# A change to a kernel

A Trainium2 kernel in raw Bass for eight cores. Each change is traced through the code before it is run; then its result is given, and at the end why.

## The inputs

From the reference program:

~~~python
kernel_name = 'mk_cond_resid_d2_seqx_r8_51d876'
~~~

The reference program's inputs, by name, type and shape, before any split over the cores:

~~~text
x: float32 [8, 128, 256]
cond_2048: float32 [8, 256]
L0_cond_Wq: float32 [128, 128]
L0_cond_Wo: float32 [128, 128]
L1_cond_ada_w: float32 [256, 1536]
L1_cond_ada_b: float32 [1536]
L1_cond_qkv_w: float32 [256, 6144]
L1_cond_qkv_b: float32 [6144]
L1_cond_out_w: float32 [2048, 256]
L1_cond_out_b: float32 [256]
L1_cond_ffn_w1: float32 [256, 1024]
L1_cond_ffn_b1: float32 [1024]
L1_cond_ffn_w2: float32 [1024, 256]
L1_cond_ffn_b2: float32 [256]
~~~

## The kernel

This version passes the check below. Parts that the changes do not touch are left out, as marked.

~~~python
from contextlib import ExitStack
import concourse.bass as bass
from concourse import mybir
F32 = mybir.dt.float32
F32R = mybir.dt.float32r
ALU = mybir.AluOpType
ACT = mybir.ActivationFunctionType
AX = mybir.AxisListType
P = 128
CORES = 8
T = 256
D = 128
NH0, DK = 8, 16
NH1, DH = 16, 128
DIM, INNER, MLP = T, NH1 * DH, 4 * T
KT = DIM // P
# ... lines 17 to 26 stand in the diff
MB = MLP // P
RAW = 4
AT = 4
# ... lines 30 to 56 stand in the diff
            return ctx.enter_context(nc.sbuf_tensor(name, shape, dt))
        semaphores = {}
        def s(name):
# ... lines 60 to 72 stand in the diff
        mod_b = sb("mod_b", [P, 8])
        gate_bc = sb("gate_bc", [P, 2, DIM])
        gate_bias = sb("gate_bias", [P, 2, DIM])
        minus_half = sb("minus_half", [P, 1])
        stats = sb("stats", [P, 2, 6])
# ... lines 78 to 110 stand in the diff
        wv_l = sb("wv_l", [P, GROUPS, KT, HPG * DH], F32R)
        wo_h = sb("wo_h", [P, GROUPS, HPG, DIM], F32R)
        wo_l = sb("wo_l", [P, GROUPS, HPG, DIM], F32R)
        x1_h = sb("x1_h", [P, KT, D], F32R)
        x1_l = sb("x1_l", [P, KT, D], F32R)
        qk = sb("qk", [P, 2, 4, D])
        v_sb = sb("v_sb", [P, 2, HPG * DH])
        nmax1 = sb("nmax1", [P, 2, 2])
        nmax1_s = sb("nmax1_s", [P, 2, 2])
        sum1 = sb("sum1", [P, 2, 2])
        inv1 = sb("inv1", [P, 2, 2])
        x2 = sb("x2", [P, DIM])
# ... lines 123 to 148 stand in the diff
        bank_t, bank_o = (banks[5], banks[0]), banks[7]
        bank_a = [banks[6]] * (PAIRS - 2) + [banks[1], banks[2]]
        bank_x2 = banks[3:5]
        bank_h = [banks[i] for i in (0, 1, 2, 5)]
        bank_f = banks[6]
# ... lines 154 to 162 left out
        def ln_rstd(pool, l):
            pool.wait_ge(s(f"ln_moments{l}"), 1)
            pool.tensor_scalar(var_eps[:, l:l + 1], moments[:, l, 1:2], LN_EPS, None, ALU.add).then_inc(s(f"ln_eps{l}"), 1)
# ... lines 166 to 168 left out
        def ln_normal(dve, l, src):
            dve.wait_ge(s(f"ln_rstd{l}"), 1)
            dve.tensor_scalar(xn[:, :], src[:, :], moments[:, l, 0:1], rstd[:, l:l + 1],
                              ALU.subtract, ALU.mult).then_inc(s(f"ln_normal{l}"), 1)
        def ln_turn(pe, l, bank):
            pe.wait_ge(s(f"ln_normal{l}"), 1)
            for k in range(KT):
                pe.transpose(bank[k][:, 0:P], xn[:, k * P:(k + 1) * P], ident[:, :]).then_inc(s(f"ln_turned{l}"), 1)
        def ln_modulate_act(act, l, bank, dst):
            act.wait_ge(s("modulation"), l + 1)
            act.wait_ge(s(f"ln_turned{l}"), 1)
            act.activation(dst[:, 0, :], bank[0][:, 0:P], ACT.Identity, bias=mod[:, 4 * l:4 * l + 1],
                           scale=mod[:, 4 * l + 2:4 * l + 3]).then_inc(s(f"ln_modulated{l}"), 1)
        def ln_modulate_dve(dve, l, bank, dst):
            dve.wait_ge(s("modulation"), l + 1)
            dve.wait_ge(s(f"ln_turned{l}"), 2)
            dve.tensor_scalar(dst[:, 1, :], bank[1][:, 0:P], mod[:, 4 * l + 3:4 * l + 4], mod[:, 4 * l + 1:4 * l + 2],
                              ALU.mult, ALU.add).then_inc(s(f"ln_modulated{l}"), 1)
# ... lines 187 to 192 left out
        def _(sp):
            def load_qk(p):
                sp.dma_start(wqk[:, p, :, :, :].rearrange("p k w n -> p (k w n)"), w_qk[p])\
                  .then_inc(s(f"ld_qk{p}"), 16)
            def load_chunk(i):
                if i >= RAW:
# ... lines 199 to 208 stand in the diff
            sp.dma_start(w_o[:, :, :, :], wo_t).then_inc(s("ld_w_o"), 16)
            load_qk(0)
            load_chunk(1)
            sp.dma_start(rows_bc[:, :], rows.partition_broadcast(P)).then_inc(s("ld_rows"), 16)
# ... lines 213 to 215 left out
            load_qk(2)
            load_chunk(4)
            for p in range(3, PAIRS):
                load_qk(p)
# ... lines 220 to 246 stand in the diff
            for l in range(2):
                last = pool.tensor_scalar(mod_b[:, 4 * l:4 * l + 4], tab[:, ADA_B + 6 * l:ADA_B + 6 * l + 4], 1.0, 0.0,
                                          ALU.mult, ALU.add)
            last.then_inc(s("mod_b_copied"), 1)
# ... lines 251 to 265 stand in the diff
                hi, lo = (t[:, g, :, :].rearrange("p a n -> p (a n)") for t in (hi, lo))
                pool.wait_ge(s(f"ld_chunk{i}"), 16)
                if what == "o":
                    whole = raw[:, i % RAW, :].rearrange("p (j n) -> p j n", j=HPG)
                    pool.tensor_tensor(whole, whole, gate_bc[:, 0, :].unsqueeze(1).to_broadcast([P, HPG, DIM]), ALU.mult)\
                        .then_inc(s("weights_gated"), 1)
                    pool.wait_ge(s("weights_gated"), g + 1)
                pool.tensor_scalar(hi, raw[:, i % RAW, :], 1.0, 0.0, ALU.mult, ALU.add).then_inc(s("weights_high"), 1)
                pool.wait_ge(s("weights_high"), i + 1)
                pool.tensor_tensor(lo, raw[:, i % RAW, :], hi.bitcast(F32), ALU.subtract)\
# ... lines 276 to 279 left out
            pool.wait_ge(s("gates_read"), 1)
            pool.wait_ge(s("ld_rows"), 16)
            pool.tensor_tensor(gate_bc[:, :, :].rearrange("p g n -> p (g n)"), gate_bc[:, :, :].rearrange("p g n -> p (g n)"),
                               rows_bc[:, GATE_ROWS:GATE_ROWS + 2 * DIM], ALU.add).then_inc(s("gates"), 1)
            pool.wait_ge(s("gates"), 1)
            for i in range(3, len(CHUNKS)):
                split(i)
            for i in range(SPLIT_MB // 2):
# ... lines 288 to 291 left out
                pool.tensor_scalar(w2_h[:, two, :], w2[:, two, :], 1.0, 0.0, ALU.mult, ALU.add).then_inc(s("w2_high"), 1)
                pool.wait_ge(s("w2_high"), i + 1)
                pool.tensor_tensor(w2_l[:, two, :], w2[:, two, :], w2_h[:, two, :].bitcast(F32), ALU.subtract)\
                    .then_inc(s("w2_split"), 1)
            ln_rstd(pool, 1)
            pool.wait_ge(s("x_base"), 1)
            pool.tensor_tensor(x_base[:, :], x_base[:, :], x2[:, :], ALU.add).then_inc(s("x_base"), 1)
        @blk.tensor
        def _(pe):
# ... lines 301 to 352 stand in the diff
                    for k in range(KT):
                        mm = pe.matmul(bank_mod[l][:, i:i + 1], ada[:, k, col * P:(col + 1) * P], temb[:, k:k + 1],
                                       start=(k == 0), stop=(k == KT - 1))
                mm.then_inc(s("modulation_products"), 1)
            def gates(k):
                if k == 0:
                    pe.wait_ge(s("temb_wide"), 1)
                pe.matmul(bank_gates[:, :].rearrange("p (g n) -> p g n", g=2), temb_wide[:, k, :],
                          ada[:, k, :].rearrange("p (h g n) -> p h g n", h=2, g=3)[:, :, 2, :],
                          start=(k == 0), stop=(k == KT - 1)).then_inc(s("gate_products"), 1)
            def weigh(bank, a, k, columns):
                for half in range(2):
                    for j in range(4):
                        h = 4 * a + j
                        mm = pe.matmul(bank[32 * j:32 * j + 32, 0:P], columns(k, h, half),
# ... lines 368 to 385 stand in the diff
            def project(a):
# ... lines 387 to 443 stand in the diff
                    pe.wait_ge(s("qk_biased"), p - 1)
                for w in range(4):
                    for k in range(KT):
                        mm = pe.matmul(bank_qk[p % 2][:, w * D:(w + 1) * D], wqk[:, p, k, w, :], x1[:, k, :],
                                       start=(k == 0), stop=(k == KT - 1))
                mm.then_inc(s("qk_products"), 1)
            def project_v(g):
# ... lines 451 to 456 stand in the diff
                    mm = three(pe, bank_v[:, :], x1_h[:, k, :], x1_l[:, k, :], wv_h[:, g, k, :], wv_l[:, g, k, :],
                               k == 0, k == KT - 1)
                mm.then_inc(s("v_products"), 1)
            def scores(p):
# ... lines 461 to 463 left out
                for a in range(2):
                    mm = pe.matmul(bank_s[p % 2][:, a * D:(a + 1) * D], qk[:, p % 2, 2 * a, :], qk[:, p % 2, 2 * a + 1, :],
                                   start=True, stop=True)
                mm.then_inc(s("scores"), 1)
            def turn(p):
                pe.wait_ge(s("probs"), p + 1)
                if 1 <= p < PAIRS - 1:
                    pe.wait_ge(s("probs_t"), p)
                for a in range(2):
                    mm = pe.transpose(bank_t[p // (PAIRS - 1)][:, a * D:(a + 1) * D], prob[:, p % 2, a, :], ident[:, :])
                mm.then_inc(s("probs_turned"), 1)
# ... lines 475 to 483 stand in the diff
                    mm = pe.matmul(bank_a[p][:, a * D:(a + 1) * D], v_sb[:, (p // 2) % 2, j * DH:(j + 1) * DH],
                                   prob_t[:, p % 2, a * D:(a + 1) * D], start=True, stop=True)
                mm.then_inc(s("attended"), 1)
            def out_project(p):
# ... lines 488 to 490 left out
                for a in range(2):
                    j = 2 * (p % 2) + a
                    if p < PAIRS - 1:
                        mm = three(pe, bank_o[:, 0:DIM], at_h[:, p % AT, a, :], at_l[:, p % AT, a, :],
                                   wo_h[:, p // 2, j, :], wo_l[:, p // 2, j, :], p == 0 and a == 0, False)
                    else:
                        mm = pe.matmul(bank_o[:, 0:DIM], at_last[:, a, :], last_w_o[:, j, :], start=False, stop=(a == 1))
                mm.then_inc(s("out_products"), 1)
            pe.wait_ge(s("ln_modulated0"), KT)
# ... lines 500 to 504 left out
            for p in range(PAIRS - 2):
# ... lines 506 to 513 left out
            turn(PAIRS - 2)
            out_project(PAIRS - 5)
            attend(PAIRS - 2)
            out_project(PAIRS - 4)
            turn(PAIRS - 1)
            out_project(PAIRS - 3)
            attend(PAIRS - 1)
# ... lines 521 to 529 stand in the diff
                    pe.wait_ge(s("ld_w1"), 16)
                if m >= len(bank_h):
                    pe.wait_ge(s("hidden"), m - len(bank_h) + 1)
                for k in range(KT):
                    mm = pe.matmul(bank_h[m % len(bank_h)][:, 0:D], w1[:, k, m * P:(m + 1) * P], x2_t[:, k, :],
                                   start=(k == 0), stop=(k == KT - 1))
                mm.then_inc(s("hidden_products"), 1)
            def ffn_out(m):
                start, stop = m == 0, m == MB - 1
                if m < SPLIT_MB:
                    pe.wait_ge(s("w2_split"), m // 2 + 1)
                    pe.wait_ge(s("hidden_low"), m + 1)
                    three(pe, bank_f[:, 0:DIM], hidden_h[:, m, :], hidden_l[:, m, :], w2_h[:, m, :], w2_l[:, m, :],
                          start, stop)
                else:
                    pe.wait_ge(s("w2_gated"), m // 2 + 1)
                    pe.wait_ge(s("hidden"), m + 1)
                    mm = pe.matmul(bank_f[:, 0:DIM], hidden[:, m, :], w2[:, m, :], start=start, stop=stop)
                if m == MB - 1:
                    mm.then_inc(s("ffn_products"), 1)
            for m in range(3):
                ffn_in(m)
            for m in range(MB):
                if m + 3 < MB:
                    ffn_in(m + 3)
# ... lines 555 to 574 stand in the diff
                act.wait_ge(s("value_columns_zeroed"), 1)
                v = bank_values[:, 0:2 * P].rearrange("p (k h e) -> p k h e", k=2, h=NH0)
                for half in range(2):
                    for k in range(2):
                        last = act.activation(v_cols[:, k, :, half, 16 * half:16 * half + 16], v[:, k, :, :], ACT.Copy)
                last.then_inc(s("value_columns"), 1)
# ... lines 581 to 592 stand in the diff
                    act.wait_ge(s("out_products"), p - AT + 1)
                for a in range(2):
                    h = 2 * p + a
                    last = act.activation(at_h[:, p % AT, a, :], bank_a[p][:, a * D:(a + 1) * D], ACT.Identity,
                                          bias=qkv_b[:, 2 * NH1 + h:2 * NH1 + h + 1], scale=1.0)
                last.then_inc(s("attention_high"), 1)
            def softmax_exp(p):
# ... lines 600 to 603 left out
                for a in range(2):
                    last = act.activation(prob[:, p % 2, a, :], bank_s[p % 2][:, a * D:(a + 1) * D], ACT.Exp,
                                          bias=nmax1_s[:, p % 2, a:a + 1], scale=SCALE1, accum_out=sum1[:, p % 2, a:a + 1])
                last.then_inc(s("exps1"), 1)
            def values_out(g):
# ... lines 609 to 611 left out
                act.activation(v_sb[:, g % 2, :], bank_v[:, :], ACT.Copy).then_inc(s("v_read"), 1)
            def probs_out(p):
# ... lines 614 to 616 left out
                act.activation(prob_t[:, p % 2, :], bank_t[p // (PAIRS - 1)][:, 0:2 * D], ACT.Copy).then_inc(s("probs_t"), 1)
# ... lines 618 to 620 left out
            for p in range(PAIRS - 2):
# ... lines 622 to 625 left out
                if p == PAIRS - 3:
                    probs_out(PAIRS - 2)
                softmax_exp(p + 2)
            attention_high(PAIRS - 2)
            probs_out(PAIRS - 1)
            act.activation(warm[:, 1:2], nmax1_s[:, 0, 0:1], ACT.Gelu)
            ln_modulate_act(act, 1, bank_x2, x2_t)
            for m in range(MB):
                act.wait_ge(s("hidden_products"), m + 1)
                act.activation(hidden[:, m, :], bank_h[m % len(bank_h)][:, 0:D], ACT.Gelu,
# ... lines 636 to 679 stand in the diff
                dve.reciprocal(inv_sum0[:, a, :], bank_sums[a][:, 0:P]).then_inc(s("inverse_sums"), 1)
                dve.wait_ge(s("inverse_sums"), a + 1)
                dve.wait_ge(s("weighed"), a + 1)
                dve.tensor_tensor(context0[:, a, :], bank_context[a][:, 0:P], inv_sum0[:, a, :], ALU.mult)\
                   .then_inc(s("normalised"), 1)
            def modulation(l):
                dve.wait_ge(s("modulation_products"), l + 1)
                if l == 0:
# ... lines 688 to 712 stand in the diff
            dve.tensor_tensor(xm[:, :], bank_out0[:, 0:T], x_in[:, :], ALU.add).then_inc(s("layer0_out"), 1)
            ln_moments(dve, 0, xm, s("layer0_out"))
            ln_normal(dve, 0, xm)
            modulation(0)
            ln_modulate_dve(dve, 0, bank_x1, x1)
            dve.wait_ge(s("x1_high"), 1)
            dve.tensor_tensor(x1_l[:, :, :], x1[:, :, :], x1_h[:, :, :].bitcast(F32), ALU.subtract)\
               .then_inc(s("x1_low"), 1)
            def qk_biased(p):
# ... lines 722 to 724 left out
                bias = qkv_b[:, 0:2 * NH1].rearrange("p (w h) -> p h w", w=2)[:, 2 * p:2 * p + 2, :]
                dve.tensor_tensor(qk[:, p % 2, :, :].rearrange("p (a w) n -> p a w n", a=2),
                                  bank_qk[p % 2][:, :].rearrange("p (a w n) -> p a w n", a=2, w=2),
                                  bias.unsqueeze(3).to_broadcast([P, 2, 2, D]), ALU.add).then_inc(s("qk_biased"), 1)
            def softmax_max(p):
                dve.wait_ge(s("scores"), p + 1)
                dve.tensor_reduce(nmax1[:, p % 2, :], bank_s[p % 2][:, 0:2 * D].rearrange("p (a t) -> p a t", a=2),
                                  AX.X, ALU.max, negate=True).then_inc(s("row_max1"), 1)
# ... lines 733 to 735 left out
                dve.tensor_scalar(nmax1_s[:, p % 2, :], nmax1[:, p % 2, :], SCALE1, None, ALU.mult)\
                   .then_inc(s("row_max_scaled1"), 1)
            def softmax_divide(p):
# ... lines 739 to 741 left out
                dve.tensor_tensor(prob[:, p % 2, :, :], prob[:, p % 2, :, :],
                                  inv1[:, p % 2, :].unsqueeze(2).to_broadcast([P, 2, D]), ALU.mult)\
                   .then_inc(s("probs"), 1)
            def attention_low(p):
                dve.wait_ge(s("attention_high"), p + 1)
                for a in range(2):
                    h = 2 * p + a
                    last = dve.scalar_tensor_tensor(out=at_l[:, p % AT, a, :], in0=bank_a[p][:, a * D:(a + 1) * D],
# ... lines 750 to 752 left out
            def attention_whole(p):
                dve.wait_ge(s("attended"), p + 1)
                dve.tensor_tensor(at_last[:, :, :], bank_a[p][:, 0:2 * D].rearrange("p (a n) -> p a n", a=2),
                                  qkv_b[:, 2 * NH1 + 2 * p:2 * NH1 + 2 * p + 2].unsqueeze(2).to_broadcast([P, 2, D]),
                                  ALU.add).then_inc(s("attention_low"), 1)
# ... lines 758 to 764 left out
            def gate_biases():
                dve.wait_ge(s("gates"), 1)
# ... lines 767 to 769 left out
            def gate_w2(i):
                if i == 0:
                    dve.wait_ge(s("ld_w2"), 16)
                two = slice(2 * i, 2 * i + 2)
                dve.tensor_tensor(w2[:, two, :], w2[:, two, :], gate_bc[:, 1, :].unsqueeze(1).to_broadcast([P, 2, DIM]),
                                  ALU.mult).then_inc(s("w2_gated"), 1)
            def residuals():
                dve.wait_ge(s("gate_bias"), 1)
                dve.tensor_tensor(x_gate[:, :], xm[:, :], gate_bias[:, 0, :], ALU.add).then_inc(s("x_gate"), 1)
                dve.tensor_tensor(x_base[:, :], xm[:, :], gate_bias[:, 1, :], ALU.add).then_inc(s("x_base"), 1)
            for p in range(PAIRS - 2):
# ... lines 781 to 784 left out
                elif p <= MB // 2:
# ... lines 786 to 791 left out
            attention_low(PAIRS - 2)
            attention_whole(PAIRS - 1)
            dve.wait_ge(s("out_products"), PAIRS)
            dve.wait_ge(s("x_gate"), 1)
            dve.tensor_tensor(x2[:, :], bank_o[:, 0:DIM], x_gate[:, :], ALU.add).then_inc(s("attention_out"), 1)
# ... lines 797 to 799 left out
            ln_modulate_dve(dve, 1, bank_x2, x2_t)
            for m in range(SPLIT_MB):
                dve.wait_ge(s("hidden"), m + 1)
                dve.tensor_copy(hidden_h[:, m, :], hidden[:, m, :]).then_inc(s("hidden_high"), 1)
                dve.wait_ge(s("hidden_high"), m + 1)
                dve.tensor_tensor(hidden_l[:, m, :], hidden[:, m, :], hidden_h[:, m, :].bitcast(F32), ALU.subtract)\
                   .then_inc(s("hidden_low"), 1)
            dve.wait_ge(s("ffn_products"), 1)
            dve.wait_ge(s("x_base"), 2)
            dve.tensor_tensor(result[:, :], bank_f[:, 0:DIM], x_base[:, :], ALU.add).then_inc(s("result"), 1)
def lay_out(inputs):
    import numpy as np
    c = np.ascontiguousarray
# ... lines 813 to 820 stand in the diff
    qkv = i["L1_cond_qkv_w"].reshape(KT, P, 3, NH1, DH)
    w_qk = qkv[:, :, 0:2].reshape(KT, P, 2, PAIRS, 2, DH).transpose(3, 1, 0, 4, 2, 5).reshape(PAIRS, P, KT * 4 * DH)
# ... lines 823 to 829 stand in the diff
        "w_2": c(i["L1_cond_ffn_w2"].reshape(MB, P, DIM).transpose(1, 0, 2).reshape(P, MB * DIM)),
        "rows": np.concatenate([i["L1_cond_ada_b"][2 * DIM:3 * DIM], i["L1_cond_ada_b"][5 * DIM:6 * DIM],
                                i["L1_cond_out_b"], i["L1_cond_ffn_b2"]]),
# ... lines 833 to 842 stand in the diff
    import concourse.bacc as bacc
    from concourse.bass_utils import run_bass_kernel_spmd
    nc = bacc.Bacc("TRN2", target_bir_lowering=False, num_devices=CORES)
    cores = lay_out(inputs)
    aps = {n: nc.dram_tensor(n + "_dram", a.shape, mybir.dt.from_np(a.dtype), kind="ExternalInput").ap()
           for n, a in cores[0].items()}
    aps["out"] = nc.dram_tensor("out_dram", (D, DIM), F32, kind="ExternalOutput").ap()
    build_program(nc, **aps)
    result = run_bass_kernel_spmd(nc, [{n + "_dram": a for n, a in core.items()} for core in cores],
                                  core_ids=list(range(CORES)))
    return np.stack([result.results[b]["out_dram"] for b in range(CORES)])
~~~

## The check

Each version is built for the chip and then run in the instruction-level simulator with its race detector on. The run must end, and the outputs must be finite and agree with the reference within bounds. A version can fail by a data race, a semaphore race, a deadlock, NaN or inf, wrong values, a read of memory that it has not written, or a refusal by the build. The simulator fills memory that was never written with NaN and refuses most reads of bytes that still belong to an earlier tile. The race detector takes semaphore waits and drains, with what follows from them, as order. Queue order serves between TensorE's matmuls and transposes, except in the row-tile case below; on another engine it does not order a compute instruction's write after an earlier compute instruction's read, whatever the distance. It also counts as data races, when nothing orders them, two engines on one PSUM bank and 32-partition quadrant, reads included; two matmuls from different row tiles of one tiling mode into one bank and quadrant; and two Pool instructions in which different Q7 cores both read or both write the same 16 partitions, the cores being counted from each operand's start partition. A wait on an engine's compute instruction covers its earlier compute instructions. Most reads of SBUF or PSUM bytes last written under another tensor's name are refused, padding included.

## Change 1, to the kernel above

~~~diff
--- before.py
+++ after.py
@@ -17,10 +17,11 @@
 NEG = 1e30
 LN_EPS = 1e-6
 SCALE1 = float(DH) ** -0.5
-HEAD_ROWS = 64
-MASK_ROW = 3 * DK
-MAX_ROW = MASK_ROW + 3
-HEAD_PAIRS = NH0 // 2
+HEAD_ROWS = 32
+MASK_ROW = DK
+MAX_ROW = DK + 1
+TILES = 2
+TILE_HEADS = NH0 // TILES
 PAIRS = NH1 // 2
 HPG = 4
 GROUPS = NH1 // HPG
@@ -30,27 +31,22 @@
 W2_AFTER = 3
 V_STEPS = (0, 3, 5)
 SPLIT_MB = MB - 2
-BUSY = (8, 2, 2, 1, 1, 3, 1, 4, 3)
-ROLES, TEMB, ADA_B, QKV_B, B1 = 0, 7, 9, 21, 69
-TABLE = 77
+BUSY = (10, 2, 2, 4, 3)
+X_IN, MASK, W_REP = 0, T, 2 * T
+FRONT = 2 * T + TILES * P
+ROLES, TEMB, ADA_B, QKV_B, B1, W_Q = 0, 2, 4, 16, 64, 72
+TABLE = 72 + P
 GATE_ROWS, OUT_B_ROW, B2_ROW = 0, 2 * DIM, 3 * DIM
 def row_roles():
     import numpy as np
-    t = np.zeros((P, 7), np.float32)
-    t[1, 4] = -1.0
-    for i in range(2):
-        o = i * HEAD_ROWS
-        t[o:o + 3 * DK, 2] = DK ** -0.5
-        t[o + DK:o + 2 * DK, 1] = -1.0
-        t[o + 2 * DK:o + 3 * DK, 0] = -1.0
-        t[o + MASK_ROW:o + MASK_ROW + 3, 2] = NEG
-        t[o + MASK_ROW:o + MASK_ROW + 3, 3] = -NEG
-        t[o + MASK_ROW + 1, 1] = -1.0
-        t[o + MASK_ROW + 2, 0] = -1.0
-        t[o + MAX_ROW:o + MAX_ROW + 2, 3] = 1.0
-    t[:, 5:7] = t[:, 1:2] * t[:, 2:4]
+    t = np.zeros((P, 2), np.float32)
+    for j in range(TILE_HEADS):
+        o = j * HEAD_ROWS
+        t[o:o + DK, 0] = DK ** -0.5
+        t[o + MASK_ROW] = NEG, -NEG
+        t[o + MAX_ROW, 1] = 1.0
     return t
-def build_program(nc, x, cond, table, rows, wq_rep, wq_t, wo_t, ada_w, w_qk, w_v, w_out, w_1, w_2, out):
+def build_program(nc, front, table, rows, wo_t, ada_w, w_qk, w_v, w_out, w_1, w_2, out):
     ctx = ExitStack()
     with ctx:
         def sb(name, shape, dt=F32):
@@ -60,13 +56,16 @@
             if name not in semaphores:
                 semaphores[name] = ctx.enter_context(nc.semaphore("s_" + name))
             return semaphores[name]
+        head = sb("head", [P, FRONT])
+        x_in, mask_bc = head[:, X_IN:X_IN + T], head[:, MASK:MASK + T]
+        w_rep = head[:, W_REP:].rearrange("p (g n) -> p g n", g=TILES)
         tab = sb("tab", [P, TABLE])
         rows_bc = sb("rows_bc", [P, 4 * DIM])
-        role = tab[:, ROLES:ROLES + 7]
+        role = tab[:, ROLES:ROLES + 2]
         temb = tab[:, TEMB:TEMB + KT]
         qkv_b = tab[:, QKV_B:QKV_B + 3 * NH1]
+        w_q = tab[:, W_Q:W_Q + P]
         ident = sb("ident", [P, P])
-        x_in = sb("x_in", [P, T])
         ada = sb("ada", [P, KT, 6 * DIM])
         temb_wide = sb("temb_wide", [P, KT, P])
         mod = sb("mod", [P, 8])
@@ -78,33 +77,22 @@
         moments = sb("moments", [P, 2, 2])
         var_eps = sb("var_eps", [P, 2])
         rstd = sb("rstd", [P, 2])
-        mask_bc = sb("mask_bc", [P, T])
         x_masked = sb("x_masked", [P, T])
-        mask_high = sb("mask_high", [2, T], F32R)
-        mask_parts = sb("mask_parts", [2, T], F32R)
-        mask_rows = sb("mask_rows", [2, P], F32R)
-        w_rep = sb("w_rep", [P, HEAD_PAIRS, P])
-        w_q = sb("w_q", [P, P])
+        mask_row = sb("mask_row", [1, P])
         w_o = sb("w_o", [P, 2, 2, P])
         ones_c = sb("ones_c", [P, 2, 32])
-        minus_low = sb("minus_low", [2, 1])
         ones = nc.const_aps.tensor(1.0, [P, P], F32)
-        zh = sb("zh", [P, HEAD_PAIRS, T], F32R)
-        zr = sb("zr", [P, HEAD_PAIRS, T])
-        zrh = sb("zrh", [P, HEAD_PAIRS, T], F32R)
-        left = sb("left", [P, HEAD_PAIRS, T], F32R)
-        left_max = sb("left_max", [P, HEAD_PAIRS, T], F32R)
-        right = sb("right", [P, HEAD_PAIRS, T], F32R)
-        nmax = sb("nmax", [P, NH0, 2])
-        max_cols = sb("max_cols", [P, HEAD_PAIRS, 2, P])
+        left = sb("left", [P, TILES, T])
+        right = sb("right", [P, TILES, T])
+        left_max = sb("left_max", [P, TILES, T])
+        max_cols = sb("max_cols", [P, TILES, 2, P])
         v_cols = sb("v_cols", [P, 2, NH0, 2, 32])
         inv_sum0 = sb("inv_sum0", [P, 2, P])
         context0 = sb("context0", [P, 2, P])
         xm = sb("xm", [P, DIM])
         exp0 = sb("exp0", [P, NH0, 2, T])
-        z = exp0[:, 0:2, :, :].rearrange("p h k t -> p (h k) t")
-        w1 = exp0[:, 0:4, :, :].rearrange("p h k t -> p (h k t)").rearrange("p (k n) -> p k n", k=KT)
-        w2 = exp0[:, 4:8, :, :].rearrange("p h k t -> p (h k t)").rearrange("p (m n) -> p m n", m=MB)
+        w1 = sb("w1", [P, KT, MLP])
+        w2 = sb("w2", [P, MB, DIM])
         wqk = sb("wqk", [P, PAIRS, KT, 4, DH])
         raw = sb("raw", [P, RAW, 2 * HPG * DH])
         wv_h = sb("wv_h", [P, GROUPS, KT, HPG * DH], F32R)
@@ -123,26 +111,25 @@
         warm = sb("warm", [P, 2])
         w2_h, w2_l = (t[:, 0:2, :, :].rearrange("p g k n -> p (g k n)").rearrange("p (m n) -> p m n", m=MB)
                       for t in (wv_h, wv_l))
-        xn = v_cols[:, 0, 0:4, :, :].rearrange("p h a e -> p (h a e)")
-        x1 = v_cols[:, 1, 0:4, :, :].rearrange("p h a e -> p (h a e)").rearrange("p (k n) -> p k n", k=KT)
-        x2_t = x_masked[:, :].rearrange("p (k n) -> p k n", k=KT)
-        result = inv_sum0[:, :, :].rearrange("p a n -> p (a n)")
-        prob = max_cols[:, 0:2, :, :]
-        prob_t = max_cols[:, 2:4, :, :].rearrange("p a g n -> p a (g n)")
-        at_h = left_max[:, :, :].rearrange("p a (j n) -> p a j n", j=2)
-        at_l = zh[:, :, :].rearrange("p a (j n) -> p a j n", j=2)
-        at_last = w_o[:, 0, :, :]
-        x_gate = w_rep[:, 0:2, :].rearrange("p g n -> p (g n)")
-        x_base = w_rep[:, 2:4, :].rearrange("p g n -> p (g n)")
-        hidden_h, hidden_l = (t[:, :, :].rearrange("p g (a n) -> p (g a) n", a=2) for t in (zrh, right))
-        hidden = zr[:, :, :].rearrange("p g (a n) -> p (g a) n", a=2)
+        xn = sb("xn", [P, DIM])
+        x1 = sb("x1", [P, KT, D])
+        x2_t = sb("x2_t", [P, KT, D])
+        result = sb("result", [P, DIM])
+        prob = sb("prob", [P, 2, 2, D])
+        prob_t = sb("prob_t", [P, 2, 2 * D])
+        at_h = sb("at_h", [P, AT, 2, D], F32R)
+        at_l = sb("at_l", [P, AT, 2, D], F32R)
+        at_last = sb("at_last", [P, 2, D])
+        x_gate = sb("x_gate", [P, DIM])
+        x_base = sb("x_base", [P, DIM])
+        hidden = sb("hidden", [P, MB, D])
+        hidden_h = sb("hidden_h", [P, MB, D], F32R)
+        hidden_l = sb("hidden_l", [P, MB, D], F32R)
         banks = [ctx.enter_context(nc.psum_tensor(f"bank{i}", [P, 512], F32)) for i in range(8)]
-        bank_z = (banks[0], banks[1], banks[6], banks[7])
-        bank_q, bank_k = banks[2:6], banks[0:2]
-        bank_values, bank_gates, bank_m = banks[6], banks[6], banks[7]
-        bank_mod, bank_spare = (banks[7], banks[0]), banks[6][:, 3 * P:]
-        bank_sums, bank_context, bank_out0 = (banks[6], banks[3]), (banks[2], banks[4]), banks[5]
-        bank_x1 = banks[2:4]
+        bank_z, bank_values, bank_warm = banks[4:6], banks[6], banks[7]
+        bank_sums, bank_context, bank_out0 = (banks[0], banks[4]), (banks[1], banks[5]), banks[6]
+        bank_gates, bank_mod = banks[2], (banks[3], banks[0])
+        bank_x1 = banks[4:6]
         bank_qk = banks[0:2]
         bank_v = banks[2]
         bank_s = banks[3:5]
@@ -199,10 +186,7 @@
                     sp.wait_ge(s("weights_split"), i - RAW + 1)
                 what, g = CHUNKS[i]
                 sp.dma_start(raw[:, i % RAW, :], (w_v if what == "v" else w_out)[g]).then_inc(s(f"ld_chunk{i}"), 16)
-            sp.dma_start(x_in[:, :], x).then_inc(s("ld_x"), 16)
-            for n in range(2):
-                sp.dma_start(w_rep[:, 2 * n:2 * n + 2, :], wq_rep[n]).then_inc(s(f"ld_w_rep{n}"), 16)
-            sp.dma_start(w_q[:, :], wq_t).then_inc(s("ld_w_q"), 16)
+            sp.dma_start(head[:, :], front).then_inc(s("ld_front"), 16)
             for k in range(KT):
                 sp.dma_start(ada[:, k, :], ada_w[k]).then_inc(s("ld_ada"), 16)
             load_chunk(0)
@@ -220,27 +204,24 @@
                 if p + 2 < len(CHUNKS):
                     load_chunk(p + 2)
                 if p == W2_AFTER:
-                    sp.wait_ge(s("weighed"), 2)
-                    sp.dma_start(w2.rearrange("p m n -> p (m n)"), w_2).then_inc(s("ld_w2"), 16)
-            sp.dma_start(w1.rearrange("p k n -> p (k n)"), w_1).then_inc(s("ld_w1"), 16)
+                    sp.dma_start(w2[:, :, :].rearrange("p m n -> p (m n)"), w_2).then_inc(s("ld_w2"), 16)
+            sp.dma_start(w1[:, :, :].rearrange("p k n -> p (k n)"), w_1).then_inc(s("ld_w1"), 16)
             sp.wait_ge(s("result"), 1)
             sp.dma_start(out, result[:, :]).then_inc(s("stored"), 16)
             sp.wait_ge(s("stored"), 16)
         @blk.gpsimd
         def _(pool):
-            pool.memset(mask_rows[:, :].bitcast(F32), 0.0).then_inc(s("zeroed"), 1)
+            pool.memset(mask_row[:, :], 0.0).then_inc(s("zeroed"), 1)
             pool.memset(ident[:, :], 0.0).then_inc(s("zeroed"), 1)
             pool.memset(ones_c[:, :, :], 0.0).then_inc(s("zeroed"), 1)
-            pool.memset(minus_low[:, :], -1.0).then_inc(s("zeroed"), 1)
-            pool.memset(max_cols[:, :, :, :], 0.0).then_inc(s("max_columns_zeroed"), 1)
-            pool.wait_ge(s("zeroed"), 4)
-            pool.memset(minus_low[0:1, :], 0.0).then_inc(s("constants"), 1)
-            pool.memset(mask_rows[:, :].bitcast(F32).rearrange("p (i r) -> p i r", i=2)[:, :, MASK_ROW:MASK_ROW + 3], 1.0)\
+            pool.wait_ge(s("zeroed"), 3)
+            pool.memset(mask_row[:, :].rearrange("p (j r) -> p j r", j=TILE_HEADS)[:, :, MASK_ROW:MASK_ROW + 1], 1.0)\
                 .then_inc(s("constants"), 1)
             pool.affine_select(out=ident[:, :], in_=ident[:, :], compare_op=ALU.not_equal, fill=1.0, base=0,
                                pattern=[[-1, P]], channel_multiplier=1).then_inc(s("constants"), 1)
             for a in range(2):
                 pool.memset(ones_c[:, a, 16 * a:16 * a + 16], 1.0).then_inc(s("constants"), 1)
+            pool.memset(max_cols[:, :, :, :], 0.0).then_inc(s("max_columns_zeroed"), 1)
             pool.memset(v_cols[:, :, :, :, :], 0.0).then_inc(s("value_columns_zeroed"), 1)
             pool.memset(minus_half[:, :], -0.5).then_inc(s("exponent"), 1)
             pool.wait_ge(s("ld_table"), 16)
@@ -251,15 +232,6 @@
             pool.wait_ge(s("mod_b_copied"), 1)
             scales = mod_b[:, :].rearrange("p (l i) -> p l i", l=2)[:, :, 2:4]
             pool.tensor_scalar(scales, scales, 1.0, None, ALU.add).then_inc(s("mod_b"), 1)
-            for g in range(HEAD_PAIRS):
-                pool.wait_ge(s("queries_read"), g + 1)
-                pool.tensor_scalar(zr[:, g, :], z[:, g, :], role[:, 2:3], role[:, 3:4], ALU.mult, ALU.add)\
-                    .then_inc(s("right_scaled"), 1)
-                if g >= 2:
-                    pool.wait_ge(s("right_scaled"), g + 1)
-                    pool.wait_ge(s("right_high"), g + 1)
-                    pool.tensor_tensor(right[:, g, :], zr[:, g, :], zrh[:, g, :].bitcast(F32), ALU.add)\
-                        .then_inc(s("right_last"), 1)
             def split(i):
                 what, g = CHUNKS[i]
                 hi, lo = (wv_h, wv_l) if what == "v" else (wo_h, wo_l)
@@ -301,52 +273,50 @@
             def keep_busy(n, bank):
                 for _ in range(n):
                     pe.matmul(bank[:, 0:P], ones, ones, start=True, stop=True)
+            def mask_rows(g):
+                if g == 0:
+                    pe.wait_ge(s("constants"), 4)
+                    pe.wait_ge(s("ld_front"), 16)
+                pe.matmul(bank_z[g][:, 0:T], mask_row[:, :], mask_bc[0:1, :], start=True, stop=False)
             def queries(g):
                 if g == 0:
                     pe.wait_ge(s("masked_x"), 1)
-                if g % 2 == 0:
-                    pe.wait_ge(s(f"ld_w_rep{g // 2}"), 16)
-                pe.matmul(bank_z[g][:, 0:T], w_rep[:, g, :], x_masked[:, :], start=True, stop=False)
-                if g == 0:
-                    pe.wait_ge(s("constants"), 5)
-                    pe.wait_ge(s("mask_parts"), 1)
-                pe.matmul(bank_z[g][:, 0:T], mask_rows[:, :], mask_parts[:, :], start=False, stop=True)\
+                pe.matmul(bank_z[g][:, 0:T], w_rep[:, g, :], x_masked[:, :], start=False, stop=True)\
                   .then_inc(s("queries"), 1)
-            def scores_qk(h):
-                if h % 2 == 0:
-                    pe.wait_ge(s("left"), h // 2 + 1)
-                    pe.wait_ge(s("right" if h < 4 else "right_last"), h // 2 % 2 + 1)
-                if h >= len(bank_q):
-                    pe.wait_ge(s("row_max"), h - len(bank_q) + 1)
-                g, o = h // 2, HEAD_ROWS * (h % 2)
-                for k in range(2):
-                    mm = pe.matmul(bank_q[h % 4][:, k * T:(k + 1) * T], left[o:o + MAX_ROW, g, k * P:(k + 1) * P],
-                                   right[o:o + MAX_ROW, g, :], start=True, stop=True)
-                mm.then_inc(s("scores_q"), 1)
-            def scores_kq(h):
-                if h % 2 == 0:
-                    pe.wait_ge(s("left_with_max"), 1 + h // 2)
-                if h >= 2:
-                    pe.wait_ge(s("exps"), h - 1)
-                g, o = h // 2, HEAD_ROWS * (h % 2)
-                for k in range(2):
-                    mm = pe.matmul(bank_k[h % 2][:, k * T:(k + 1) * T],
-                                   right[o:o + MAX_ROW + 2, g, k * P:(k + 1) * P],
-                                   left_max[o:o + MAX_ROW + 2, g, :], start=True, stop=True)
-                mm.then_inc(s("scores_k"), 1)
-            def max_rows(g):
-                pe.wait_ge(s("max_columns"), g + 1)
-                if g:
-                    pe.wait_ge(s("left_with_max"), g)
-                for k in range(2):
-                    mm = pe.transpose(bank_m[:, k * P:(k + 1) * P], max_cols[:, g, k, :], ident[:, :])
-                mm.then_inc(s("max_rows"), 1)
             def values():
-                pe.wait_ge(s("ld_w_q"), 16)
+                pe.wait_ge(s("ld_table"), 16)
                 for k in range(2):
                     mm = pe.matmul(bank_values[:, k * P:(k + 1) * P], x_in[:, k * P:(k + 1) * P], w_q[:, :],
                                    start=True, stop=True)
                 mm.then_inc(s("values"), 1)
+            def scores_qk(g):
+                pe.wait_ge(s("left"), g + 1)
+                pe.wait_ge(s("right"), g + 1)
+                for k in range(2):
+                    for j in range(TILE_HEADS):
+                        o = HEAD_ROWS * j
+                        if g == 1 and k == 0 and j == 2:
+                            pe.wait_ge(s("value_columns"), 1)
+                        mm = pe.matmul(banks[TILE_HEADS * g + j][:, k * T:(k + 1) * T],
+                                       left[o:o + MAX_ROW, g, k * P:(k + 1) * P], right[o:o + MAX_ROW, g, :],
+                                       start=True, stop=True)
+                        if k == 1:
+                            mm.then_inc(s("scores_q"), 1)
+            def max_rows(g):
+                pe.wait_ge(s("row_max"), TILE_HEADS * (g + 1))
+                for k in range(2):
+                    mm = pe.transpose(banks[TILE_HEADS * g][:, k * P:(k + 1) * P], max_cols[:, g, k, :], ident[:, :])
+                mm.then_inc(s("max_rows"), 1)
+            def scores_kq(g):
+                pe.wait_ge(s("left_with_max"), g + 1)
+                for k in range(2):
+                    for j in range(TILE_HEADS):
+                        o = HEAD_ROWS * j
+                        mm = pe.matmul(banks[TILE_HEADS * g + j][:, k * T:(k + 1) * T],
+                                       right[o:o + MAX_ROW + 1, g, k * P:(k + 1) * P],
+                                       left_max[o:o + MAX_ROW + 1, g, :], start=True, stop=True)
+                        if k == 1:
+                            mm.then_inc(s("scores_k"), 1)
             def modulation(l):
                 for i in range(4):
                     col = 6 * l + i
@@ -368,18 +338,12 @@
                                        exp0[:, h, k, half * P:(half + 1) * P],
                                        start=(k == 0 and half == 0), stop=(k == 1 and half == 1))
                 return mm
-            def sums(a, k):
-                if k == 0:
-                    pe.wait_ge(s("exps"), 4 * a + 4)
-                    if a == 0:
-                        pe.wait_ge(s("value_columns"), 1)
-                    else:
-                        pe.wait_ge(s("row_max"), NH0)
-                mm = weigh(bank_sums[a], a, k, lambda k, h, half: ones_c[:, half, :])
-                if k == 1:
-                    mm.then_inc(s("summed"), 1)
+            def sums(a):
+                pe.wait_ge(s("exps"), TILE_HEADS * (a + 1))
+                for k in range(2):
+                    mm = weigh(bank_sums[a], a, k, lambda k, h, half: ones_c[:, half, :])
+                mm.then_inc(s("summed"), 1)
             def context(a):
-                pe.wait_ge(s("row_max"), NH0)
                 for k in range(2):
                     mm = weigh(bank_context[a], a, k, lambda k, h, half: v_cols[:, k, h, half, :])
                 mm.then_inc(s("weighed"), 1)
@@ -387,57 +351,37 @@
                 pe.wait_ge(s("normalised"), a + 1)
                 if a == 0:
                     pe.wait_ge(s("ld_w_o"), 16)
-                    pe.wait_ge(s("row_max"), NH0)
                 for half in range(2):
                     mm = pe.matmul(bank_out0[:, half * P:(half + 1) * P], w_o[:, a, half, :], context0[:, a, :],
                                    start=(a == 0 and half == 0), stop=(a == 1 and half == 1))
                 mm.then_inc(s("projected"), 1)
-            keep_busy(BUSY[0], bank_m)
-            for g in range(3):
+            keep_busy(BUSY[0], bank_warm)
+            for g in range(TILES):
+                mask_rows(g)
+            for g in range(TILES):
                 queries(g)
+            values()
             scores_qk(0)
             scores_qk(1)
-            queries(3)
-            scores_qk(2)
-            scores_qk(3)
-            pe.wait_ge(s("queries_high"), HEAD_PAIRS)
-            keep_busy(BUSY[1], bank_m)
-            values()
-            keep_busy(BUSY[2], bank_k[0])
+            pe.wait_ge(s("row_max"), 1)
+            keep_busy(BUSY[1], banks[0])
             max_rows(0)
-            keep_busy(BUSY[3], bank_k[0])
-            scores_qk(4)
-            scores_qk(5)
-            scores_qk(6)
-            keep_busy(BUSY[4], bank_k[0])
-            scores_qk(7)
+            pe.wait_ge(s("row_max"), 2)
+            keep_busy(BUSY[2], banks[1])
             scores_kq(0)
+            max_rows(1)
             scores_kq(1)
-            max_rows(1)
-            pe.wait_ge(s("value_columns"), 1)
-            keep_busy(BUSY[5], bank_spare)
-            scores_kq(2)
-            scores_kq(3)
-            max_rows(2)
-            keep_busy(BUSY[6], bank_spare)
-            sums(0, 0)
-            scores_kq(4)
-            scores_kq(5)
-            max_rows(3)
-            sums(0, 1)
-            scores_kq(6)
-            scores_kq(7)
+            sums(0)
             context(0)
-            sums(1, 0)
-            sums(1, 1)
+            pe.wait_ge(s("ld_ada"), 16 * KT)
+            for k in range(KT):
+                gates(k)
+            sums(1)
             context(1)
             project(0)
             project(1)
-            pe.wait_ge(s("ld_ada"), 16 * KT)
-            gates(0)
             modulation(0)
             ln_turn(pe, 0, bank_x1)
-            gates(1)
             def project_qk(p):
                 pe.wait_ge(s(f"ld_qk{p}"), 16)
                 if p >= 2:
@@ -451,6 +395,7 @@
                 pe.wait_ge(s("weights_split"), chunk_no("v", g) + 1)
                 if g == 0:
                     pe.wait_ge(s("x1_low"), 1)
+                    pe.wait_ge(s("gates_read"), 1)
                 else:
                     pe.wait_ge(s("v_read"), g)
                 for k in range(KT):
@@ -475,9 +420,7 @@
             def attend(p):
                 pe.wait_ge(s("probs_t"), p + 1)
                 pe.wait_ge(s("v_read"), p // 2 + 1)
-                if p == 0:
-                    pe.wait_ge(s("gates_read"), 1)
-                elif p < PAIRS - 2:
+                if 0 < p < PAIRS - 2:
                     pe.wait_ge(s("attention_low"), p)
                 for a in range(2):
                     j = 2 * (p % 2) + a
@@ -521,9 +464,9 @@
             out_project(PAIRS - 2)
             out_project(PAIRS - 1)
             modulation(1)
-            keep_busy(BUSY[7], bank_h[1])
+            keep_busy(BUSY[3], bank_h[1])
             ln_turn(pe, 1, bank_x2)
-            keep_busy(BUSY[8], bank_h[1])
+            keep_busy(BUSY[4], bank_h[1])
             def ffn_in(m):
                 if m == 0:
                     pe.wait_ge(s("ln_modulated1"), KT)
@@ -555,20 +498,14 @@
                 ffn_out(m)
         @blk.scalar
         def _(act):
-            act.dma_start(mask_bc[:, :], cond.partition_broadcast(P)).then_inc(s("ld_mask"), 16)
             act.dma_start(tab[:, :], table).then_inc(s("ld_table"), 16)
             act.activation(warm[:, 0:1], ones[:, 0:1], ACT.Exp)
-            act.wait_ge(s("ld_table"), 16)
-            for g in range(HEAD_PAIRS):
+            for g in range(TILES):
                 act.wait_ge(s("queries"), g + 1)
-                act.activation(z[:, g, :], bank_z[g][:, 0:T], ACT.Copy).then_inc(s("queries_read"), 1)
-                act.activation(zh[:, g, :], bank_z[g][:, 0:T], ACT.Copy).then_inc(s("queries_high"), 1)
-                act.wait_ge(s("queries_read"), g + 1)
-                act.activation(zrh[:, g, :], z[:, g, :], ACT.Identity,
-                               bias=role[:, 6:7], scale=role[:, 5:6]).then_inc(s("right_high"), 1)
+                act.activation(left[:, g, :], bank_z[g][:, 0:T], ACT.Copy).then_inc(s("left"), 1)
             def exponentials(h):
                 act.wait_ge(s("scores_k"), h + 1)
-                act.activation(exp0[:, h, :, :].rearrange("p k t -> p (k t)"), bank_k[h % 2][:, :], ACT.Exp)\
+                act.activation(exp0[:, h, :, :].rearrange("p k t -> p (k t)"), banks[h][:, :], ACT.Exp)\
                    .then_inc(s("exps"), 1)
             def value_columns():
                 act.wait_ge(s("values"), 1)
@@ -581,12 +518,12 @@
             value_columns()
             for h in range(NH0):
                 exponentials(h)
+            act.wait_ge(s("gate_products"), KT)
+            act.activation(gate_bc[:, :, :].rearrange("p g n -> p (g n)"), bank_gates[:, :], ACT.Copy)\
+               .then_inc(s("gates_read"), 1)
             ln_modulate_act(act, 0, bank_x1, x1)
             act.wait_ge(s("ln_modulated0"), KT)
             act.activation(x1_h[:, :, :], x1[:, :, :], ACT.Copy).then_inc(s("x1_high"), 1)
-            act.wait_ge(s("gate_products"), KT)
-            act.activation(gate_bc[:, :, :].rearrange("p g n -> p (g n)"), bank_gates[:, :], ACT.Copy)\
-               .then_inc(s("gates_read"), 1)
             def attention_high(p):
                 act.wait_ge(s("attended"), p + 1)
                 if p >= AT:
@@ -636,44 +573,26 @@
                                bias=tab[:, B1 + m:B1 + m + 1], scale=1.0).then_inc(s("hidden"), 1)
         @blk.vector
         def _(dve):
-            dve.wait_ge(s("ld_mask"), 16)
-            dve.wait_ge(s("ld_x"), 16)
+            dve.wait_ge(s("ld_front"), 16)
             dve.tensor_tensor(x_masked[:, :], x_in[:, :], mask_bc[:, :], ALU.mult).then_inc(s("masked_x"), 1)
-            dve.tensor_copy(mask_high[:, :], mask_bc[0:2, :]).then_inc(s("mask_high"), 1)
-            dve.wait_ge(s("constants"), 1)
-            dve.wait_ge(s("mask_high"), 1)
-            dve.scalar_tensor_tensor(out=mask_parts[:, :], in0=mask_high[:, :].bitcast(F32), scalar=minus_low[:, :],
-                                     in1=mask_bc[0:2, :], op0=ALU.mult, op1=ALU.add).then_inc(s("mask_parts"), 1)
-            dve.wait_ge(s("ld_table"), 16)
-            dve.tensor_copy(temb_wide[:, :, :], temb[:, :].unsqueeze(2).to_broadcast([P, KT, P])).then_inc(s("temb_wide"), 1)
-            def left_operand(g):
-                dve.wait_ge(s("queries_high"), g + 1)
-                dve.scalar_tensor_tensor(out=left[:, g, :], in0=zh[:, g, :].bitcast(F32), scalar=role[:, 0:1],
-                                         in1=z[:, g, :], op0=ALU.mult, op1=ALU.add).then_inc(s("left"), 1)
             def right_operand(g):
-                dve.wait_ge(s("right_scaled"), g + 1)
-                dve.wait_ge(s("right_high"), g + 1)
-                dve.tensor_tensor(right[:, g, :], zr[:, g, :], zrh[:, g, :].bitcast(F32), ALU.add)\
+                if g == 0:
+                    dve.wait_ge(s("ld_table"), 16)
+                dve.wait_ge(s("queries"), g + 1)
+                dve.tensor_scalar(right[:, g, :], bank_z[g][:, 0:T], role[:, 0:1], role[:, 1:2], ALU.mult, ALU.add)\
                    .then_inc(s("right"), 1)
             def row_max(h):
+                g, j = divmod(h, TILE_HEADS)
+                if h == 0:
+                    dve.wait_ge(s("max_columns_zeroed"), 1)
                 dve.wait_ge(s("scores_q"), h + 1)
-                dve.tensor_reduce(nmax[:, h, :], bank_q[h % 4][:, :].rearrange("p (k t) -> p k t", k=2),
-                                  AX.X, ALU.max, negate=True).then_inc(s("row_max"), 1)
-            def max_high(g):
-                if g == 0:
-                    dve.wait_ge(s("max_columns_zeroed"), 1)
-                dve.wait_ge(s("row_max"), 2 * g + 2)
-                dve.tensor_copy(max_columns(g)[:, :, :, MAX_ROW].bitcast(F32R), nmax[:, 2 * g:2 * g + 2, :])\
-                   .then_inc(s("max_high"), 1)
-            def max_low(g):
-                dve.wait_ge(s("max_high"), g + 1)
-                dve.tensor_tensor(max_columns(g)[:, :, :, MAX_ROW + 1], nmax[:, 2 * g:2 * g + 2, :],
-                                  max_columns(g)[:, :, :, MAX_ROW], ALU.subtract).then_inc(s("max_columns"), 1)
-            def max_columns(g):
-                return max_cols[:, g, :, :].rearrange("p k (i r) -> p i k r", i=2)
+                dve.tensor_reduce(max_cols[:, g, :, HEAD_ROWS * j + MAX_ROW],
+                                  banks[h][:, :].rearrange("p (k t) -> p k t", k=2), AX.X, ALU.max, negate=True)\
+                   .then_inc(s("row_max"), 1)
             def left_with_max(g):
                 dve.wait_ge(s("max_rows"), g + 1)
-                dve.tensor_tensor(left_max[:, g, :], bank_m[:, 0:T], left[:, g, :].bitcast(F32), ALU.add)\
+                dve.wait_ge(s("left"), g + 1)
+                dve.tensor_tensor(left_max[:, g, :], banks[TILE_HEADS * g][:, 0:T], left[:, g, :], ALU.add)\
                    .then_inc(s("left_with_max"), 1)
             def divide(a):
                 dve.wait_ge(s("summed"), a + 1)
@@ -688,25 +607,15 @@
                     dve.wait_ge(s("mod_b"), 1)
                 dve.tensor_tensor(mod[:, 4 * l:4 * l + 4], bank_mod[l][:, 0:4], mod_b[:, 4 * l:4 * l + 4], ALU.add)\
                    .then_inc(s("modulation"), 1)
-            left_operand(0)
-            right_operand(0)
-            left_operand(1)
-            row_max(0)
-            right_operand(1)
-            row_max(1)
-            for g in range(HEAD_PAIRS - 1):
-                max_high(g)
-                if g == 0:
-                    left_operand(2)
-                row_max(2 * g + 2)
-                max_low(g)
-                if g == 0:
-                    left_operand(3)
-                row_max(2 * g + 3)
-                left_with_max(g)
-            max_high(HEAD_PAIRS - 1)
-            max_low(HEAD_PAIRS - 1)
-            left_with_max(HEAD_PAIRS - 1)
+            for g in range(TILES):
+                right_operand(g)
+            for h in range(TILE_HEADS + 1):
+                row_max(h)
+            left_with_max(0)
+            for h in range(TILE_HEADS + 1, NH0):
+                row_max(h)
+            left_with_max(1)
+            dve.tensor_copy(temb_wide[:, :, :], temb[:, :].unsqueeze(2).to_broadcast([P, KT, P])).then_inc(s("temb_wide"), 1)
             divide(0)
             divide(1)
             dve.wait_ge(s("projected"), 2)
@@ -813,8 +722,7 @@
     i = {k: np.asarray(v) for k, v in inputs.items()}
     wq_t = i["L0_cond_Wq"].T
     rep = np.zeros((P, NH0, HEAD_ROWS), np.float32)
-    for n in range(3):
-        rep[:, :, n * DK:(n + 1) * DK] = wq_t.reshape(P, NH0, DK)
+    rep[:, :, 0:DK] = wq_t.reshape(P, NH0, DK)
     wo_t = np.zeros((4, 2, DK, 2, 2, D), np.float32)
     for half in range(2):
         wo_t[:, half, :, :, half, :] = i["L0_cond_Wo"].T.reshape(2, 4, DK, D).transpose(1, 2, 0, 3)
@@ -823,7 +731,7 @@
     w_v = qkv[:, :, 2].reshape(KT, P, GROUPS, HPG * DH).transpose(2, 1, 0, 3).reshape(GROUPS, P, KT * HPG * DH)
     w_out = i["L1_cond_out_w"].reshape(GROUPS, HPG, DH, DIM).transpose(0, 2, 1, 3).reshape(GROUPS, P, HPG * DIM)
     shared = {
-        "wq_rep": c(rep.reshape(P, 2, HEAD_PAIRS // 2, P).transpose(1, 0, 2, 3)), "wq_t": c(wq_t), "wo_t": wo_t.reshape(P, 2, 2, D),
+        "wo_t": wo_t.reshape(P, 2, 2, D),
         "ada_w": i["L1_cond_ada_w"].reshape(KT, P, 6 * DIM),
         "w_qk": c(w_qk), "w_v": c(w_v), "w_out": c(w_out),
         "w_1": c(i["L1_cond_ffn_w1"].reshape(KT, P, MLP).transpose(1, 0, 2).reshape(P, KT * MLP)),
@@ -833,10 +741,11 @@
     }
     cores = []
     for b in range(CORES):
+        front = np.concatenate([i["x"][b], np.broadcast_to(i["cond_2048"][b], (P, T)), rep.reshape(P, TILES * P)], axis=1)
         table = np.concatenate([
             row_roles(), i["cond_2048"][b].reshape(KT, P).T, i["L1_cond_ada_b"].reshape(12, P).T,
-            i["L1_cond_qkv_b"].reshape(3 * NH1, DH).T, i["L1_cond_ffn_b1"].reshape(MB, P).T], axis=1)
-        cores.append({"x": i["x"][b], "cond": i["cond_2048"][b], "table": c(table), **shared})
+            i["L1_cond_qkv_b"].reshape(3 * NH1, DH).T, i["L1_cond_ffn_b1"].reshape(MB, P).T, wq_t], axis=1)
+        cores.append({"front": c(front), "table": c(table), **shared})
     return cores
 def kernel(**inputs):
     import numpy as np
~~~

### Trace

1. The hunks in the diff's order.
   - Constants: `HEAD_ROWS` 32, `MASK_ROW` 16, `MAX_ROW` 17, `TILES` 2, `TILE_HEADS` 4. New table offsets, with `TABLE` = 72+128 = 200 and `FRONT` = 512+256 = 768. `row_roles` has two columns.
   - SBUF: `head` replaces `x_in`, `mask_bc` and `w_rep`; `w_q` moves into `tab`. `zh`, `zr`, `zrh`, `nmax` and the mask splits go; `left`, `right`, `left_max` and `max_cols` halve.
   - SBUF: `w1`, `w2`, `xn`, `x1`, `x2_t`, `result`, `prob`, `prob_t`, `at_h`, `at_l`, `at_last`, `x_gate`, `x_base`, `hidden`, `hidden_h` and `hidden_l` turn from views into tensors of their own.
   - PSUM: `bank_z` = banks 4, 5; values 6; warm 7; head h scores in `banks[h]`; sums 0, 4; context 1, 5; `bank_out0` 6; gates 2; modulation 3, 0.
   - SP: one `ld_front` load; the `weighed` wait before `w2` goes. Pool: `constants` now reaches 4; the `zr`/`right` loop goes.
   - PE: `mask_rows`, `queries`, row-tiled scores, `max_rows`, a new sequence; gates come earlier. ACT: `left` straight from `bank_z`; `gates_read` comes earlier. DVE: `right_operand` straight from `bank_z`; `row_max` writes `max_cols`; `temb_wide` comes later.
   - Host: the `front` and `table` layouts.

2. Shapes. `rep` is [128, 8, 32], so 256 columns = `TILES * P`. Front is 256+256+256 = 768. Table is 2+2+12+48+8+128 = 200, with `W_Q` = 72 at its end. These agree with the offsets.

3. Do the new rows form the scores? Row 32j+16 of z is the mask from `mask_row`; rows 32j..32j+15 are the head. `right` row 16 is NEG·m−NEG and row 17 is 0·z+1 = 1. `left` row 17 is 0, so `left_max` row 17 becomes the negated maximum after the transpose. `scores_qk` takes 17 rows, `scores_kq` 18. The algebra holds.

4. Is the row tiling ordered? In `scores_qk(0)`, j = 0..3 read partitions 0, 32, 64, 96 and write banks 0..3; with g = 1, banks 4..7. In `scores_qk` each bank gets one row tile in that mode, for k = 0 and k = 1 alike. Starts at 0/32/64/96 are legal tile positions.

5. Is bank 6 overwritten while ACT reads the values? At g = 1, k = 0, j = 2, `pe.wait_ge(s("value_columns"), 1)` stands before the matmul, and ACT raises it after the last of its four copies. The order is there.

6. Who reads `bank_z[g]`? ACT has `act.wait_ge(s("queries"), g + 1)` followed by `act.activation(left[:, g, :], bank_z[g][:, 0:T], ...)`. DVE has `dve.wait_ge(s("queries"), g + 1)` followed by `dve.tensor_scalar(right[:, g, :], bank_z[g][:, 0:T], ...)`. For g = 0 both are released at `queries` = 1 on bank 4, and for g = 1 at 2 on bank 5. DVE waits for neither `left` nor any later ACT increment before its read, and ACT waits for no `right`. `ld_table` orders DVE's reads only after a DMA. Before the change only ACT read the query results in `bank_z[g]`. The Trainium skill's PSUM page counts ScalarE-read with VectorE-read on one bank and quadrant as a collision. This is a data race in simulation, if the build is reached.

7. Do the PE waits close? `max_rows(0)` needs `row_max` 4; DVE then does `row_max(4)`, which needs `scores_q` 5, and `scores_qk(1)` is already issued. `left_with_max(0)` follows and frees `scores_kq(0)`. `max_rows(1)` needs `row_max` 8, which DVE reaches before `left_with_max(1)`. `gates(0)` needs `temb_wide`, which comes after that. No cycle is seen.

8. Reuse of banks after scores. `sums(0)` writes bank 0 after `exps` 4; `sums(1)` writes bank 4 after `exps` 8; gates write bank 2 after `exps` 4. `project(0)` writes bank 6 after `normalised` 1, and PE has waited for `exps` 8 in `sums(1)`. `project_v(0)` on bank 2 now waits for `gates_read`. All are covered.

9. The removed `weighed` wait protected `exp0` from the `w2` load. `w2` is now its own tensor, so nothing overlaps there.

10. Is there room? Many views became tensors, so a sum is due. All allocations sit in one `ExitStack`, none is freed early, and both allocation ranges are printed. Bytes per partition:
    - `exp0` 16384, `w1` 8192, `w2` 8192, `wqk` 8·2·4·128·4 = 32768: running 65536.
    - `raw` 16384, `wv_h`+`wv_l` 32768, `wo_h`+`wo_l` 32768: 147456.
    - `ada` 12288, `v_cols` 4096, `rows_bc` 4096, `gate_bc`+`gate_bias` 4096: 172032.
    - `qk` 4096, `v_sb` 4096: 180224.
    - `left`, `right`, `left_max` 6144, `max_cols` 2048: 188416.
    - `head` 3072, `tab` 800: 192288.
    - `x_masked` 1024, `w_o` 2048, `ones_c` 256, `ident` 512, `mask_row` 512, `temb_wide` 1024: 197664.
    - `inv_sum0`+`context0` 2048, `xm` 1024, `x2` 1024, `x1_h`+`x1_l` 2048: 203808.
    - `xn`, `x1`, `x2_t`, `result` 4096; `prob`, `prob_t` 4096; `at_h`, `at_l` 8192; `at_last`, `x_gate`, `x_base` 3072; three hidden tensors 12288: together 31744, running 235552.

11. Against what limit? The Trainium skill's SBUF page gives 224 KiB active per partition, 229376 bytes, with about 208 KiB = 212992 usable after the DMA-descriptor scratch. The total of 235552 exceeds both, before small tensors such as `stats` and `mod`.

12. Is the sum credible for the passing version? Undoing the change gives:
    - Minus `w1`/`w2` (16384) and the 31744: 187424.
    - Plus 6144 for the full `left`, `right`, `left_max`, 12288 for `zh`, `zr`, `zrh`, and 2048 for `max_cols`: 207904.
    - `x_in`, `mask_bc`, `w_rep`, `w_q` at 4608 in place of 3072: 209440. The smaller `tab` (308): 208948.
    - Mask rows and parts at 2560 in place of 512: 210996. `nmax` and `minus_low` add 68: 211064.

    That is under 212992 with room for the small tensors, so the old version fits tightly and the views were what made it fit. The count agrees with a kernel that builds.

13. Ranking. The overflow of about 22 KiB is met when `sbuf_tensor` allocates during the build, on every schedule, and no line frees anything. The `bank_z` collision of step 6 would be the next fault but needs a run. The forecast is that the build refuses the kernel for lack of SBUF space.

Verdict before the run: the build refuses it (chance of passing: 2 in 100).

### Result

The version was refused by the build.

~~~text
AssertionError: ran out of SBUF while allocating tensor at_h (dt.float32r[128, 4, 2, 128]); need 4096B, have 416B (base=228928, top=229344)
  line 759, in kernel: build_program(nc, **aps)
  line 120, in build_program: at_h = sb("at_h", [P, AT, 2, D], F32R)
  line 53, in sb: return ctx.enter_context(nc.sbuf_tensor(name, shape, dt))
~~~

## Why change 1 failed

Another version passed the same check. Against the failing version (the hunks that bear on the fault; 2 others are left out):

~~~diff
--- before.py
+++ after.py
@@ -91,8 +91,8 @@
         context0 = sb("context0", [P, 2, P])
         xm = sb("xm", [P, DIM])
         exp0 = sb("exp0", [P, NH0, 2, T])
-        w1 = sb("w1", [P, KT, MLP])
-        w2 = sb("w2", [P, MB, DIM])
+        w1 = exp0[:, 0:4, :, :].rearrange("p h k t -> p (h k t)").rearrange("p (k n) -> p k n", k=KT)
+        w2 = exp0[:, 4:8, :, :].rearrange("p h k t -> p (h k t)").rearrange("p (m n) -> p m n", m=MB)
         wqk = sb("wqk", [P, PAIRS, KT, 4, DH])
         raw = sb("raw", [P, RAW, 2 * HPG * DH])
         wv_h = sb("wv_h", [P, GROUPS, KT, HPG * DH], F32R)
@@ -123,8 +123,8 @@
         x_gate = sb("x_gate", [P, DIM])
         x_base = sb("x_base", [P, DIM])
         hidden = sb("hidden", [P, MB, D])
-        hidden_h = sb("hidden_h", [P, MB, D], F32R)
-        hidden_l = sb("hidden_l", [P, MB, D], F32R)
+        hidden_h, hidden_l = (t[:, 2, :, :].rearrange("p k n -> p (k n)").rearrange("p (m n) -> p m n", m=MB)
+                              for t in (wv_h, wv_l))
         banks = [ctx.enter_context(nc.psum_tensor(f"bank{i}", [P, 512], F32)) for i in range(8)]
         bank_z, bank_values, bank_warm = banks[4:6], banks[6], banks[7]
         bank_sums, bank_context, bank_out0 = (banks[0], banks[4]), (banks[1], banks[5]), banks[6]
@@ -204,8 +204,9 @@
                 if p + 2 < len(CHUNKS):
                     load_chunk(p + 2)
                 if p == W2_AFTER:
-                    sp.dma_start(w2[:, :, :].rearrange("p m n -> p (m n)"), w_2).then_inc(s("ld_w2"), 16)
-            sp.dma_start(w1[:, :, :].rearrange("p k n -> p (k n)"), w_1).then_inc(s("ld_w1"), 16)
+                    sp.wait_ge(s("weighed"), 2)
+                    sp.dma_start(w2.rearrange("p m n -> p (m n)"), w_2).then_inc(s("ld_w2"), 16)
+            sp.dma_start(w1.rearrange("p k n -> p (k n)"), w_1).then_inc(s("ld_w1"), 16)
             sp.wait_ge(s("result"), 1)
             sp.dma_start(out, result[:, :]).then_inc(s("stored"), 16)
             sp.wait_ge(s("stored"), 16)
@@ -578,8 +578,8 @@
             def right_operand(g):
                 if g == 0:
                     dve.wait_ge(s("ld_table"), 16)
-                dve.wait_ge(s("queries"), g + 1)
-                dve.tensor_scalar(right[:, g, :], bank_z[g][:, 0:T], role[:, 0:1], role[:, 1:2], ALU.mult, ALU.add)\
+                dve.wait_ge(s("left"), g + 1)
+                dve.tensor_scalar(right[:, g, :], left[:, g, :], role[:, 0:1], role[:, 1:2], ALU.mult, ALU.add)\
                    .then_inc(s("right"), 1)
             def row_max(h):
                 g, j = divmod(h, TILE_HEADS)
~~~

The build runs out of SBUF. The rule comes from the message: `need 4096B, have 416B (base=228928, top=229344)`. `sb(...)` enters each tensor in one `ExitStack`, so nothing is freed.

The change halves the score buffers but turns many views into tensors. `w1` and `w2` leave `exp0` and cost 8192 bytes each per partition. The other new tensors, from `xn` to `hidden_l`, come to 31744. Before `at_h`, the larger printed tensors sum to 212000 bytes. The base is 16928 above that, likely the 16 KiB descriptor scratch that the Trainium skill's SBUF page describes plus 544 for small tensors and padding. 416 bytes remain, and `at_h` needs 4·2·128·4 = 4096. All of the larger tensors would come to 235552, against 229344 − 16384 = 212960.

The repair views `w1` and `w2` in `exp0` again (16384 saved) and `hidden_h` and `hidden_l` in group 2 of `wv_h` and `wv_l` (8192 saved). That leaves 210976, or about 211520 with the same 544. This cures the overflow. Sharing `exp0` is why `sp.wait_ge(s("weighed"), 2)` returns before the `w2` load. In the kernel before the change, `w1`, `w2` and all the names from `xn` to `hidden_l` were views of other tensors, and the sum stayed near 211064.

On a chip. The build refuses this version, so no program exists and nothing reaches a chip.

The trace in hindsight. The forecast was right. Steps 10 and 11 decided it: 235552 bytes recounts correctly and exceeds 212992, and step 12's 211064 for the old kernel recounts too. The message places the stop at `at_h`, and its top less 16 KiB is 212960, 32 under the limit used. 

Step 6's second fault, ACT and DVE both reading `bank_z[g]` after the same `queries` count, was not run. The passing version does not have it: `right_operand` there waits for `left` and reads `left[:, g, :]`, so only ACT reads the bank. The pass also supports steps 3, 4, 5, 7 and 8 in simulation, for lines that it shares with the failing version.

To carry over. When a change gives views tensors of their own, total the bytes per partition before and after against the SBUF usable after the descriptor scratch. When a view is put back, check that the wait guarding the shared bytes comes back with it.
